# A change to a kernel

A Trainium2 kernel in Tile for eight cores. Each change is traced through the code before it is run; then its result is given, and at the end why.

## The inputs

From the reference program:

~~~python
kernel_name = 'mk_seq_postln_d1_jaxref_r4_73cf97'
~~~

The reference program's inputs, by name, type and shape, before any split over the cores:

~~~text
L0_attn_hidden_states: bfloat16 [2, 1024, 512]
L0_attn_Wq: bfloat16 [512, 2048]
L0_attn_Wk: bfloat16 [512, 2048]
L0_attn_Wv: bfloat16 [512, 2048]
L0_attn_Wo: bfloat16 [2048, 512]
L0_ffn_w_router: bfloat16 [512]
L0_ffn_wq: bfloat16 [512, 2048]
L0_ffn_bq: bfloat16 [2048]
L0_ffn_wk: bfloat16 [512, 1024]
L0_ffn_bk: bfloat16 [1024]
L0_ffn_wv: bfloat16 [512, 1024]
L0_ffn_bv: bfloat16 [1024]
L0_ffn_wo: bfloat16 [2048, 512]
L0_ffn_w_gate: bfloat16 [512, 2048]
L0_ffn_w_up: bfloat16 [512, 2048]
L0_ffn_w_down: bfloat16 [2048, 512]
L0_ffn_ln1_w: bfloat16 [512]
L0_ffn_ln2_w: bfloat16 [512]
~~~

## The kernel

This version passes the check below.

~~~python
import numpy as np
import concourse.bass as bass
from concourse import mybir
BF = mybir.dt.bfloat16
F16 = mybir.dt.float16
F32 = mybir.dt.float32
U32 = mybir.dt.uint32
ACT = mybir.ActivationFunctionType
ALU = mybir.AluOpType
AX = mybir.AxisListType
ALL = ("core_a", "core_b", "hbm")
def input_shard_spec():
    return {
        "L0_attn_Wq": (None, ALL),
        "L0_attn_Wk": (None, ALL),
        "L0_attn_Wv": (None, ALL),
        "L0_ffn_wq": (None, ALL),
        "L0_ffn_bq": (ALL,),
        "L0_ffn_wk": (None, ALL),
        "L0_ffn_bk": (ALL,),
        "L0_ffn_wv": (None, ALL),
        "L0_ffn_bv": (ALL,),
    }
def _tables():
    pos = np.arange(1024, dtype=np.float32)
    inv = (1.0 / 10000.0 ** (np.arange(0, 128, 2, dtype=np.float32) / np.float32(128))).astype(np.float32)
    ang = (pos[:, None] * inv[None, :]).astype(np.float32)
    cs = np.concatenate([np.cos(ang)] * 2 + [np.sin(ang)] * 2, axis=1).reshape(8, 128, 256)
    tok = (np.arange(8)[:, None, None] * 128 + np.arange(128)[None, :, None] + np.array([0, 1024])[None, None, :])
    r, q = np.arange(8)[:, None], np.arange(8)[None, :]
    thr = np.where(q < r, 1e-37, np.where(q == r, -3e38, 0.0)).astype(np.float32)
    thr = np.broadcast_to(thr[:, None, :], (8, 128, 8)).copy()
    own = np.where(np.arange(128)[:, None] < np.arange(128)[None, :], 1e-37, 0.0)
    return cs.astype(np.float16), tok.astype(np.float16), thr, own
def kernel(tc, ins, outs):
    import ml_dtypes
    nc = tc.nc
    out = outs[0]
    x = ins["L0_attn_hidden_states"]
    G8 = [list(range(8))]
    SC = 128.0 ** -0.5
    cs_np, tok_np, thr_np, own_np = _tables()
    cs_d = nc.inline_tensor(cs_np, name="cs_table")
    tok_d = nc.inline_tensor(tok_np, name="tok_table")
    thr_d = nc.inline_tensor(thr_np, name="thr_table")
    thro_d = nc.inline_tensor(own_np.astype(ml_dtypes.bfloat16), name="own_table")
    eye = np.eye(128, dtype=np.float32)
    eyeb_d = nc.inline_tensor(eye.astype(ml_dtypes.bfloat16), name="eye_bf")
    eyeh_d = nc.inline_tensor(eye.astype(np.float16), name="eye_h")
    eyef_d = nc.inline_tensor(eye, name="eye_f")
    iota_d = nc.inline_tensor(np.broadcast_to(np.arange(128, dtype=np.float16), (128, 128)).copy(), name="iota_f")
    corner = np.zeros((128, 384), np.float32)
    corner[64:, 0:64] = -1e30
    corner[:64, 320:384] = -1e30
    corner_d = nc.inline_tensor(corner.astype(ml_dtypes.bfloat16), name="corner")
    neg_d = nc.inline_tensor((eye * -1e30).astype(ml_dtypes.bfloat16), name="neg_eye")
    selm = np.zeros((128, 2, 128), np.float16)
    selm[0, 0, :] = 1.0
    selm[1:3, 1, :] = 1.0
    selm_d = nc.inline_tensor(selm, name="selm")
    nc.scalar.preload_act_table_set("natural_log_exp_and_others")
    with tc.sbuf_pool(name="w", bufs=1) as wp, tc.psum_pool(name="ps", bufs=2) as pp:
        pid = nc.sync.partition_id()
        def load(shape, dt, name, src, eng=None):
            t = wp.tile(shape, dt, name=name)
            (eng or nc.sync).dma_start(out=t[:], in_=src)
            return t
        idle = wp.tile([128, 512], BF, name="idle", tag="to0")
        nc.vector.memset(idle[:], 0.0)
        xx = wp.tile([128, 8192], BF, name="xx", tag="big")
        x0 = xx[:, 0:4096].rearrange("p (t d) -> p t d", d=512)
        xT0 = xx[:, 4096:8192].rearrange("p (k t) -> p k t", t=1024)
        x0v = x[0, :, :].rearrange("(t p) d -> p t d", p=128)
        nc.sync.dma_start(out=x0[:, 0:2, :], in_=x0v[:, 0:2, :])
        eyeb = load([128, 128], BF, "eyeb", eyeb_d[:, :])
        wqkv = [wp.tile([128, 4, 256], BF, name=f"w{nm}_sb") for nm in "qkv"]
        def loadw(i, eng):
            nm = ("L0_attn_Wq", "L0_attn_Wk", "L0_attn_Wv")[i]
            eng.dma_start(out=wqkv[i][:], in_=ins[nm].rearrange("(k p) n -> p k n", p=128))
        nc.sync.dma_start(out=x0[:, 2:4, :], in_=x0v[:, 2:4, :])
        loadw(0, nc.sync)
        loadw(1, nc.sync)
        nc.sync.dma_start(out=x0[:, 4:6, :], in_=x0v[:, 4:6, :])
        nc.sync.dma_start(out=x0[:, 6:8, :], in_=x0v[:, 6:8, :])
        loadw(2, nc.sync)
        cornerb = load([128, 384], BF, "cornerb", corner_d[:, :])
        nege = load([128, 128], BF, "nege", neg_d[:, :])
        eyeh = load([128, 128], F16, "eyeh", eyeh_d[:, :])
        xr = load([128, 2, 512], BF, "xr", x[:, bass.ds(pid * 128, 128), :].rearrange("b p d -> p b d"))
        cst = load([128, 256], F16, "cst", cs_d[bass.ds(pid, 1), :, :].rearrange("a p d -> (a p) d"))
        tok = load([128, 2], F16, "tok", tok_d[bass.ds(pid, 1), :, :].rearrange("a p d -> (a p) d"))
        wo_sb = wp.tile([128, 16, 512], BF, name="wo_sb")
        thr = load([128, 8], F32, "thr", thr_d[bass.ds(pid, 1), :, :].rearrange("a p r -> (a p) r"))
        thro = load([128, 128], BF, "thro", thro_d[:, :])
        eyef = load([128, 128], F32, "eyef", eyef_d[:, :])
        iota = load([128, 128], F16, "iota", iota_d[:, :])
        selt = load([128, 2, 128], F16, "selt", selm_d[:, :, :])
        wr = load([128, 512], BF, "wr", ins["L0_ffn_w_router"][:].partition_broadcast(128))
        ln_bf = wp.tile([128, 2, 4], BF, name="ln_bf")
        nc.sync.dma_start(out=ln_bf[:, 0, :], in_=ins["L0_ffn_ln1_w"].rearrange("(k p) -> p k", p=128))
        nc.sync.dma_start(out=ln_bf[:, 1, :], in_=ins["L0_ffn_ln2_w"].rearrange("(k p) -> p k", p=128))
        fin_w = wp.tile([128, 4, 512], BF, name="fin_w", tag="t4")
        nc.sync.dma_start(out=fin_w[:, :, 0:256], in_=ins["L0_ffn_wq"].rearrange("(k p) n -> p k n", p=128))
        nc.sync.dma_start(out=fin_w[:, :, 256:384], in_=ins["L0_ffn_wk"].rearrange("(k p) n -> p k n", p=128))
        nc.sync.dma_start(out=fin_w[:, :, 384:512], in_=ins["L0_ffn_wv"].rearrange("(k p) n -> p k n", p=128))
        bias_r = wp.tile([1, 384], BF, name="bias_r")
        nc.sync.dma_start(out=bias_r[:, 0:256], in_=ins["L0_ffn_bq"][:].unsqueeze(0))
        nc.sync.dma_start(out=bias_r[:, 256:384], in_=ins["L0_ffn_bk"][:].unsqueeze(0))
        bv_bf = wp.tile([128, 1], BF, name="bv_bf")
        nc.sync.dma_start(out=bv_bf[:], in_=ins["L0_ffn_bv"].rearrange("(h p) -> p h", p=128))
        fwo_sb = wp.tile([128, 16, 512], BF, name="fwo_sb")
        wg_sb = wp.tile([128, 4, 2048], BF, name="wg_sb")
        wd_sb = wp.tile([128, 16, 512], BF, name="wd_sb")
        def pieces(dst, nm, pat):
            src = ins[nm].rearrange(pat, p=128)
            n = dst.shape[1] // 4
            return [(dst[:, n * i : n * (i + 1), :], src[:, n * i : n * (i + 1), :]) for i in range(4)]
        bulk = pieces(wo_sb, "L0_attn_Wo", "(h p) n -> p h n") + pieces(fwo_sb, "L0_ffn_wo", "(h p) n -> p h n")
        bulk += pieces(wg_sb, "L0_ffn_w_gate", "(k p) n -> p k n") + pieces(wd_sb, "L0_ffn_w_down", "(h p) n -> p h n")
        def wait_for(d, inst):
            tc.add_manual_dep(
                d.ins,
                inst.ins.name,
                mybir.DependencyInfo(mybir.DependencyClass.Sync, mybir.DependencyReason.DATA),
                reason="bulk transfers leave the queues free for the exchanges",
            )
        def load_after(inst, n):
            for _ in range(n):
                dst, src = bulk.pop(0)
                wait_for(nc.sync.dma_start(out=dst, in_=src), inst)
        def behind(inst, prev):
            if prev is not None:
                tc.add_manual_dep(
                    inst.ins,
                    prev.ins.name,
                    mybir.DependencyInfo(mybir.DependencyClass.NoSync, mybir.DependencyReason.DATA),
                    reason="issue order",
                )
        ones_f = wp.tile([128, 128], F32, name="ones_f")
        nc.gpsimd.memset(ones_f[:], 1.0)
        ones_h = wp.tile([128, 1], F16, name="ones_h")
        nc.gpsimd.memset(ones_h[:], 1.0)
        mean_h = wp.tile([128, 128], F16, name="mean_h")
        nc.gpsimd.memset(mean_h[:], 1.0 / 512.0)
        eps5 = wp.tile([128, 1], F32, name="eps5")
        nc.gpsimd.memset(eps5[:], 1e-5)
        epsq = wp.tile([128, 1], F32, name="epsq")
        nc.gpsimd.memset(epsq[:], 0.25e-5)
        eps6 = wp.tile([128, 1], F32, name="eps6")
        nc.gpsimd.memset(eps6[:], 1e-6)
        ext = wp.tile([128, 2, 128], F16, name="ext")
        nc.gpsimd.memset(ext[:], 0.0)
        nc.gpsimd.tensor_copy(ext[:, :, 0], tok[:])
        ln_f = wp.tile([128, 2, 4], F32, name="ln_f")
        nc.gpsimd.tensor_copy(ln_f[:], ln_bf[:])
        bv_f = wp.tile([128, 1], F32, name="bv_f")
        nc.gpsimd.tensor_copy(bv_f[:], bv_bf[:])
        w7 = wp.tile([128, 4, 640], F16, name="w7")
        lnq = wp.tile([128, 4], F32, name="lnq")
        nc.gpsimd.tensor_scalar_mul(lnq[:], ln_f[:, 0, :], SC)
        for k in range(4):
            nc.gpsimd.tensor_scalar_mul(w7[:, k, 0:256], fin_w[:, k, 0:256], lnq[:, k : k + 1])
            nc.gpsimd.tensor_scalar_mul(w7[:, k, 256:384], fin_w[:, k, 256:384], ln_f[:, 0, k : k + 1])
            nc.gpsimd.tensor_scalar_mul(w7[:, k, 512:640], fin_w[:, k, 384:512], ln_f[:, 0, k : k + 1])
        nc.gpsimd.tensor_scalar_mul(w7[:, :, 384:448], w7[:, :, 320:384], -1.0)
        nc.gpsimd.tensor_copy(w7[:, :, 448:512], w7[:, :, 256:320])
        brow = wp.tile([128, 512], F16, name="brow")
        nc.gpsimd.memset(brow[:], 0.0)
        nc.gpsimd.tensor_scalar_mul(brow[0:1, 0:256], bias_r[:, 0:256], SC)
        nc.gpsimd.tensor_copy(brow[0:1, 256:384], bias_r[:, 256:384])
        nc.gpsimd.tensor_scalar_mul(brow[0:1, 384:448], brow[0:1, 320:384], -1.0)
        nc.gpsimd.tensor_copy(brow[0:1, 448:512], brow[0:1, 256:320])
        wsum = wp.tile([128, 1], F32, name="wsum")
        minus = wp.tile([128, 1], F16, name="minus")
        nc.gpsimd.tensor_scalar_mul(minus[:], eyeh[:, 0:1], -1.0)
        xT1 = wp.tile([128, 8, 4, 128], BF, name="xT1")
        rh = [[wp.tile([128, 8, 128], F16, name=f"rh{b}{h}") for h in range(2)] for b in range(2)]
        sall = [wp.tile([128, 8, 1], F32, name=f"sall{b}") for b in range(2)]
        rx = [wp.tile([128, 8, 64], F16, name=f"rx{b}") for b in range(2)]
        rxe = [wp.tile([128, 8, 48], F16, name=f"rxe{b}") for b in range(2)]
        hall = [wp.tile([128, 8, 64], F16, name=f"hall{b}") for b in range(2)]
        call = [wp.tile([128, 8, 96], F16, name=f"call{b}") for b in range(2)]
        ra = wp.tile([128, 8, 2, 2, 16], F16, name="ra")
        tall = [wp.tile([128, 8, 512], BF, name=f"tall{b}") for b in range(2)]
        fin_all = wp.tile([128, 2, 512], BF, name="fin_all")
        idx_all = wp.tile([128, 2], F32, name="idx_all")
        def ps(tag, shape, dt=F32):
            return pp.tile(shape, dt, name=f"ps_{tag}", tag=tag)
        shared = [xT1[:], fin_all[:], idx_all[:], ra[:]]
        for b in range(2):
            shared += [rh[b][0][:], rh[b][1][:], sall[b][:], rx[b][:], rxe[b][:], hall[b][:], call[b][:], tall[b][:]]
        with tc.collective(replica_groups=G8, shared_outs=shared, sems=20) as cc:
            sems = list(cc.sems)
            order = tc.manual_schedule(engines={mybir.EngineType.PE, mybir.EngineType.DVE, mybir.EngineType.Activation})
            order.__enter__()
            def exchange(dst, src, **kw):
                s = sems.pop()
                n = cc.remote_dma_broadcast_einops(dst, src, remote_sem=s, **kw)
                sent = cc.last_trigger
                cc.wait_inc(s, n, acquire=[dst])
                return sent
            def allgather(dst, src, pat="R p f -> S p R f", **kw):
                return exchange(dst, src, repeat=pat, **kw)
            def alltoall(dst, src):
                return exchange(dst, src, rearrange="R p S f -> S p R f")
            def xpose(t):
                pt = ps("A" if t % 2 else "B", [128, 4, 128], BF)
                for k in range(4):
                    nc.tensor.transpose(pt[:, k, :], x0[:, t, k * 128 : (k + 1) * 128], eyeb[:])
                if t % 2:
                    nc.scalar.activation(xT0[:, :, t * 128 : (t + 1) * 128], pt[:], ACT.Copy)
                else:
                    nc.vector.tensor_copy(xT0[:, :, t * 128 : (t + 1) * 128], pt[:])
            QT = [[wp.tile([128, 1024], F16, name=f"QT{b}{h}", tag=f"QT{h}") for h in range(2)] for b in range(2)]
            KT = [[wp.tile([128, 1024], F16, name=f"KT{b}{h}", tag=f"KT{h}") for h in range(2)] for b in range(2)]
            V = [wp.tile([128, 8, 256], F16, name=f"V{b}") for b in range(2)]
            def xcols(b, k, t0, t1):
                if b == 0:
                    return xT0[:, k, t0 * 128 : t1 * 128]
                return xT1[:, t0:t1, k, :] if t1 - t0 > 1 else xT1[:, t0, k, :]
            def proj(dst, w_sb, b, h, scale, c, gate=None):
                pq = ps("A", [128, 512])
                for k in range(4):
                    m = nc.tensor.matmul(pq[:], w_sb[:, k, h * 128 : (h + 1) * 128], xcols(b, k, 4 * c, 4 * c + 4), start=(k == 0), stop=(k == 3))
                    if k == 0:
                        behind(m, gate)
                nc.scalar.activation(dst[:, c * 512 : (c + 1) * 512], pq[:], ACT.Copy, scale=scale)
            def projV(b, t2, gate=None):
                pv = ps("A", [128, 2, 256])
                for u in range(2):
                    for k in range(4):
                        t = 2 * t2 + u
                        m = nc.tensor.matmul(pv[:, u, :], xcols(b, k, t, t + 1), wqkv[2][:, k, :], start=(k == 0), stop=(k == 3))
                        if u == 0 and k == 0:
                            behind(m, gate)
                nc.scalar.activation(V[b][:, 2 * t2 : 2 * t2 + 2, :], pv[:], ACT.Copy)
            def warm(n, tag="A", cols=512, src=None):
                w = ps(tag, [128, 512])
                src = wo_sb[:, 0, :] if src is None else src
                for _ in range(n):
                    nc.tensor.matmul(w[:, 0:cols], src[:, 0:128], src[:, 0:cols], start=True, stop=True)
            class Pair:
                pass
            def scores(b, h, i0):
                o = Pair()
                o.b, o.h, o.i0, o.rng, o.p, o.sm = b, h, i0, [], [], []
                banks = []
                for i in (i0, i0 + 1):
                    lo, hi = max(0, i - 1), min(7, i + 1)
                    n = hi - lo + 1
                    off = lo - (i - 1)
                    o.rng.append((i, lo, n, off))
                    s = ps("S", [128, 384])
                    banks.append(s)
                    a, e = off * 128, (off + n) * 128
                    nc.tensor.matmul(s[:, a:e], QT[b][h][:, i * 128 : (i + 1) * 128], KT[b][h][:, lo * 128 : (hi + 1) * 128], start=True, stop=True)
                for (i, lo, n, off), s in zip(o.rng, banks):
                    a, e = off * 128, (off + n) * 128
                    nmx = wp.tile([128, 1], F32, name="nmx", bufs=4)
                    sn = wp.tile([128, 384], F32, name="sn", bufs=3)
                    nc.vector.tensor_tensor_reduce(sn[:, a:e], s[:, a:e], cornerb[:, a:e], -1.0, 3e38, ALU.add, ALU.min, nmx[:])
                    p = wp.tile([128, 384], F16, name="p", bufs=4)
                    sm = wp.tile([128, 1], F32, name="sm", bufs=4)
                    nc.scalar.activation(p[:, a:e], sn[:, a:e], ACT.Exp, bias=nmx[:], scale=-1.0, accum_out=sm[:])
                    o.p.append(p)
                    o.sm.append(sm)
                return o
            def normalise(o):
                for (i, lo, n, off), p, sm in zip(o.rng, o.p, o.sm):
                    a, e = off * 128, (off + n) * 128
                    rs = wp.tile([128, 1], F32, name="rs", bufs=4)
                    nc.vector.reciprocal(rs[:], sm[:])
                    nc.vector.tensor_scalar_mul(p[:, a:e], p[:, a:e], rs[:])
            def transposes(o):
                o.tp = ps("T", [128, 2, 384], F16)
                for (i, lo, n, off), p in zip(o.rng, o.p):
                    for c in range(n):
                        c0 = (off + c) * 128
                        o.last = nc.tensor.transpose(o.tp[:, i - o.i0, c0 : c0 + 128], p[:, c0 : c0 + 128], eyeh[:])
            def probs(o, eng):
                o.pT = wp.tile([128, 768], F16, name="pT", bufs=3)
                a = o.rng[0][3] * 128
                e = 384 + (o.rng[1][3] + o.rng[1][2]) * 128
                tpf = o.tp[:].rearrange("p u f -> p (u f)")
                if eng == "both":
                    nc.vector.tensor_copy(o.pT[:, a:384], tpf[:, a:384])
                    nc.scalar.activation(o.pT[:, 384:e], tpf[:, 384:e], ACT.Copy)
                elif eng == "dve":
                    nc.vector.tensor_copy(o.pT[:, a:e], tpf[:, a:e])
                else:
                    nc.scalar.activation(o.pT[:, a:e], tpf[:, a:e], ACT.Copy)
            def values(o, av):
                for i, lo, n, off in o.rng:
                    for c in range(n):
                        c0 = (i - o.i0) * 384 + (off + c) * 128
                        nc.tensor.matmul(av[:, (i % 4) * 128 : (i % 4 + 1) * 128], V[o.b][:, lo + c, o.h * 128 : (o.h + 1) * 128], o.pT[:, c0 : c0 + 128], start=(c == 0), stop=(c == n - 1))
            def Q(b, h, c):
                return lambda: proj(QT[b][h], wqkv[0], b, h, SC, c)
            def K(b, h, c):
                return lambda: proj(KT[b][h], wqkv[1], b, h, 1.0, c)
            def Vp(b, t2):
                return lambda: projV(b, t2)
            z = [wp.tile([128, 512], F16, name=f"z{b}") for b in range(2)]
            cr = [wp.tile([128, 1], F32, name=f"cr{b}") for b in range(2)]
            sc = [wp.tile([128, 1], F32, name=f"sc{b}") for b in range(2)]
            xsT = wp.tile([128, 4, 2, 16], F32, name="xsT")
            hown = wp.tile([128, 2, 64], F16, name="hown")
            cow = wp.tile([128, 2, 6, 16], F16, name="cow")
            qx = [wp.tile([128, 2, 2, 128], F16, name=f"qx{b}") for b in range(2)]
            kx = [wp.tile([128, 2, 2, 128], F16, name=f"kx{b}") for b in range(2)]
            ga = wp.tile([128, 8, 2, 2, 16], F16, name="ga")
            fv = [wp.tile([128, 128], F16, name=f"fv{b}") for b in range(2)]
            Y = [None, None]
            def wo_part(b, h, g0=0, g1=8):
                if h == 0 and g0 == 0:
                    Y[b] = ps("A", [128, 512])
                    nc.tensor.matmul(Y[b][:], eyeb[:], xr[:, b, :], start=True, stop=False)
                for g in range(g0, g1):
                    m = nc.tensor.matmul(Y[b][:], rh[b][h][:, g, :], wo_sb[:, 2 * g + h, :], start=False, stop=(h == 1 and g == 7))
                return m
            lnst = {}
            def score_stats(b):
                y = Y[b]
                st = wp.tile([128, 6], F32, name="st")
                mv = wp.tile([128, 2], F32, name="mv")
                nc.vector.bn_stats(st[:], y[:])
                nc.vector.bn_aggr(mv[:], st[:])
                rstd = wp.tile([128, 1], F32, name="rstd")
                nc.scalar.activation(rstd[:], mv[:, 1:2], ACT.Ln, bias=eps5[:])
                nc.scalar.activation(rstd[:], rstd[:], ACT.Exp, scale=-0.5)
                lnst[b] = mv, rstd
            def score_send(b):
                y, (mv, rstd) = Y[b], lnst[b]
                yw = wp.tile([128, 1], F32, name="yw")
                junk = wp.tile([128, 512], BF, name="junk", tag="sn", bufs=3)
                nc.vector.scalar_tensor_tensor(junk[:], y[:], 1.0, wr[:], ALU.mult, ALU.mult, accum_out=yw[:])
                t0 = wp.tile([128, 1], F32, name="t0")
                nc.vector.tensor_scalar(t0[:], mv[:, 0:1], wsum[:], yw[:], ALU.mult, ALU.subtract)
                nc.vector.scalar_tensor_tensor(sc[b][:], t0[:], -1.0, rstd[:], ALU.mult, ALU.mult)
                allgather(sall[b][:], sc[b][:])
            def score_rows(b):
                y, (mv, rstd) = Y[b], lnst[b]
                nmr = wp.tile([128, 1], F32, name="nmr")
                nc.vector.scalar_tensor_tensor(nmr[:], mv[:, 0:1], -1.0, rstd[:], ALU.mult, ALU.mult)
                nc.scalar.activation(z[b][:], y[:], ACT.Identity, bias=nmr[:], scale=rstd[:])
                nc.vector.tensor_copy(ext[:, b, 1:2], sc[b][:])
                nc.vector.tensor_sub(ext[:, b, 2:3], sc[b][:], ext[:, b, 1:2])
                nc.vector.tensor_scalar(cr[b][:], mv[:, 1:2], rstd[:], rstd[:], ALU.mult, ALU.mult)
                nc.scalar.activation(cr[b][:], cr[b][:], ACT.Ln, bias=epsq[:])
                nc.scalar.activation(cr[b][:], cr[b][:], ACT.Exp, scale=-0.5)
            tos = {}
            def make_rows(b):
                tos[b] = wp.tile([128, 512], BF, name="to", tag=f"to{b}")
                nc.scalar.activation(tos[b][:], z[b][:], ACT.Copy, scale=cr[b][:])
            def spread_rows(b):
                return allgather(tall[b][:], tos[b][:])
            def store_rows(b, inst):
                d = nc.sync.dma_start(out=out[b, :, :].rearrange("(r p) f -> p r f", p=128), in_=tall[b][:])
                wait_for(d, inst)
            srs = [wp.tile([128, 128], F32, name=f"srs{b}", tag="srs") for b in range(2)]
            gms = {}
            POOL_R = (6, 7)
            dgs = {}
            def own_diag(b):
                dgs[b] = wp.tile([128, 128], F32, name="dg")
                nc.vector.tensor_scalar_mul(dgs[b][:], eyef[:], sc[b][:])
            def own_row(b):
                srow = ps("B", [128, 128])
                nc.tensor.matmul(srow[:], ones_f[:], dgs[b][:], start=True, stop=True)
                nc.scalar.activation(srs[b][:], srow[:], ACT.Copy)
            def compare(b):
                gms[b] = wp.tile([128, 9, 128], F16, name="gm", tag="t4") if b == 0 else gms[0]
                gm = gms[b]
                nc.vector.scalar_tensor_tensor(gm[:, 8, :], srs[b][:], sc[b][:], thro[:], ALU.subtract, ALU.is_lt)
                for r in range(8):
                    eng = nc.gpsimd if r in POOL_R else nc.vector
                    gms["last"] = eng.tensor_scalar(gm[:, r, :], srs[b][:], sall[b][:, r, :], thr[:, r : r + 1], ALU.subtract, ALU.is_lt)
            sel = wp.tile([128, 128], F16, name="sel")
            def rank(b):
                rk = ps("B", [128, 1])
                for n, r in enumerate((8, 0, 1, 2, 3, 4, 5, 6, 7)):
                    nc.tensor.matmul(rk[:], gms[b][:, r, :], ones_h[:], start=(n == 0), stop=(n == 8))
                nc.vector.tensor_scalar(sel[:], iota[:], rk[:], None, ALU.is_equal)
            gxt = {}
            def gather_x(b):
                gxt[b] = gx_t = wp.tile([128, 896], F16, name="gx", tag=f"KT{b}")
                gx = gx_t[:, 0:512].rearrange("p (s k c) -> p s k c", s=8, k=4)
                for u in range(2):
                    g = ps("T", [128, 2, 128])
                    for k in (0, 1):
                        nc.tensor.matmul(g[:, k, :], z[b][:, (2 * u + k) * 128 : (2 * u + k + 1) * 128], sel[:], start=True, stop=True)
                    gv = g[:].rearrange("p k (s c) -> p s k c", c=16)
                    if u == 0 or b == 0:
                        nc.scalar.activation(gx[:, :, 2 * u : 2 * u + 2, :], gv, ACT.Copy)
                    else:
                        nc.vector.tensor_copy(gx[:, :, 2:4, :], gv)
                return alltoall(rx[b][:], gx.rearrange("p s k c -> p s (k c)"))
            def gather_e(b):
                ge = gxt[b][:, 512:896].rearrange("p (s k c) -> p s k c", s=8, k=3)
                g = ps("T", [128, 3, 128])
                for k, lhs in enumerate((ext[:, b, :], cst[:, 0:128], cst[:, 128:256])):
                    nc.tensor.matmul(g[:, k, :], lhs, sel[:], start=True, stop=True)
                gv = g[:].rearrange("p k (s c) -> p s k c", c=16)
                if b == 0:
                    nc.scalar.activation(ge, gv, ACT.Copy)
                else:
                    nc.vector.tensor_copy(ge, gv)
                alltoall(rxe[b][:], ge.rearrange("p s k c -> p s (k c)"))
            sqs = {}
            def own_slots(b):
                xs = ps("A", [128, 64])
                for r in range(8):
                    nc.tensor.matmul(xs[:], eyeh[:], rx[b][:, r, :], start=(r == 0), stop=(r == 7))
                nc.scalar.activation(hown[:, b, :], xs[:], ACT.Copy)
                allgather(hall[b][:], hown[:, b, :])
                sqs[b] = wp.tile([128, 64], F16, name="sqo")
                nc.scalar.activation(sqs[b][:], xs[:], ACT.Square)
            def own_rows(b):
                ms = ps("T", [128, 16])
                for k in range(4):
                    nc.tensor.matmul(ms[:], mean_h[:], sqs[b][:, k * 16 : (k + 1) * 16], start=(k == 0), stop=(k == 3))
                lnm = wp.tile([128, 16], F32, name="lnm")
                nc.scalar.activation(lnm[:], ms[:], ACT.Ln, bias=eps6[:])
                xe = ps("T", [128, 48])
                for r in range(8):
                    nc.tensor.matmul(xe[:], eyeh[:], rxe[b][:, r, :], start=(r == 0), stop=(r == 7))
                co = cow[:, b]
                rro = wp.tile([128, 16], F32, name="rro")
                nc.vector.tensor_copy(co[:, 5, :], xe[:, 0:16])
                nc.scalar.activation(rro[:], lnm[:], ACT.Exp, scale=-0.5)
                nc.scalar.activation(co[:, 3, :], lnm[:], ACT.Exp, scale=0.5)
                nc.scalar.activation(co[:, 4, :], lnm[:], ACT.Exp, scale=-0.5)
                nc.vector.tensor_mul(co[:, 0:2, :], xe[:, 16:48].rearrange("p (j c) -> p j c", c=16), rro[:].unsqueeze(1).broadcast_to([128, 2, 16]))
                nc.vector.scalar_tensor_tensor(co[:, 2, :], xe[:, 16:32], -1.0, rro[:], ALU.mult, ALU.mult)
                allgather(call[b][:], co.rearrange("p j c -> p (j c)"))
            mk = [wp.tile([128, 128], BF, name=f"mk{b}") for b in range(2)]
            class Qkv:
                def __init__(self, b):
                    self.b, self.H, self.C = b, hall[b], call[b]
                    self.nk = 128 * (b + 1)
                    self.res, self.rs, self.pT = {}, {}, {}
                def project(self, i0, i1):
                    if i0 == 0:
                        self.pq = ps("A" if self.b else "S", [128, 4, 128])
                    for i in range(i0, i1):
                        for k in range(4):
                            nc.tensor.matmul(self.pq[:, i, :], w7[:, k, i * 128 : (i + 1) * 128], self.H[:, :, k * 16 : (k + 1) * 16], start=(i == 0 and k == 0), stop=False)
                def start(self):
                    self.hT = wp.tile([128, 4, 128], F16, name="hT", bufs=2)
                    self.eT = wp.tile([128, 2, 128], F16, name="eT", bufs=2)
                    nc.scalar.activation(self.hT[:].rearrange("p k (r c) -> p k r c", c=16), self.H[:].rearrange("p r (k c) -> p k r c", c=16), ACT.Copy)
                def tokens(self, prev):
                    behind(nc.gpsimd.tensor_copy(self.eT[:].rearrange("p j (r c) -> p j r c", c=16), self.C[:, :, 64:96].rearrange("p r (j c) -> p j r c", c=16)), prev)
                def keys(self):
                    b = self.b
                    nc.tensor.matmul(pkey[:, b * 128 : (b + 1) * 128], selt[:, 0, :], self.eT[:, 1, :], start=True, stop=True)
                    nc.tensor.matmul(pkey[:, 256 + 2 * b : 257 + 2 * b], self.eT[:, 1, :], minus[:], start=True, stop=True)
                    nc.tensor.matmul(pkey[:, 257 + 2 * b : 258 + 2 * b], self.eT[:, 0, :], eyeh[:, 0:1], start=True, stop=True)
                def mask(self):
                    b = self.b
                    nc.scalar.activation(mk[b][:], pkey[:, b * 128 : (b + 1) * 128], ACT.Relu, bias=col[:, 2 * b : 2 * b + 1])
                def bias(self):
                    for i in range(4):
                        nc.tensor.matmul(self.pq[:, i, :], brow[:, i * 128 : (i + 1) * 128], self.C[:, :, 48:64], start=False, stop=(i == 3))
                def vals(self):
                    for k in range(4):
                        nc.tensor.matmul(pv[:, self.b, :], self.hT[:, k, :], w7[:, k, 512:640], start=(k == 0), stop=(k == 3))
                def vals_out(self):
                    nc.scalar.activation(fv[self.b][:], pv[:, self.b, :], ACT.Copy, scale=col[:, 2 * self.b + 1 : 2 * self.b + 2])
                def rope(self):
                    b = self.b
                    pk = self.pq[:, 2:4, :].rearrange("p i (r c) -> p i r c", c=16)
                    for j in range(2):
                        cs = self.C[:, :, j * 16 : (j + 2) * 16].rearrange("p r (j c) -> p j r c", c=16)
                        nc.vector.tensor_mul(kx[b][:, j].rearrange("p i (r c) -> p i r c", c=16), pk, cs)
                    cs = self.C[:, :, 0:32].rearrange("p r (j c) -> p j r c", c=16)
                    for h in range(2):
                        q = self.pq[:, h, :].rearrange("p (r c) -> p r c", c=16).unsqueeze(1).broadcast_to([128, 2, 8, 16])
                        nc.vector.tensor_mul(qx[b][:, h].rearrange("p j (r c) -> p j r c", c=16), q, cs)
                def score(self, h):
                    b, nk = self.b, self.nk
                    s = ps("A" if b else "S", [128, 256])
                    o = b * 128
                    for j in range(2):
                        for u in range(2):
                            nc.tensor.matmul(s[:, o : o + 128], qx[b][:, h, j, :], kx[b][:, j, u, :], start=(j == 0 and u == 0), stop=False)
                    if b == 1:
                        for j in range(2):
                            for u in range(2):
                                nc.tensor.matmul(s[:, 0:128], qx[b][:, h, j, :], kx[0][:, j, u, :], start=False, stop=False)
                    nc.tensor.matmul(s[:, o : o + 128], nege[:], mk[b][:], start=False, stop=True)
                    nmx = wp.tile([128, 1], F32, name="fnmx", bufs=4)
                    nc.vector.tensor_reduce(nmx[:], s[:, 0:nk], axis=AX.X, op=ALU.max, negate=True)
                    p = wp.tile([128, 256], F16, name="fp", bufs=4)
                    sm = wp.tile([128, 1], F32, name="fsm", bufs=4)
                    nc.scalar.activation(p[:, 0:nk], s[:, 0:nk], ACT.Exp, bias=nmx[:], accum_out=sm[:])
                    self.res[h] = (p, sm)
                def inverse(self, h):
                    self.rs[h] = wp.tile([128, 1], F32, name="frs", bufs=4)
                    nc.vector.reciprocal(self.rs[h][:], self.res[h][1][:])
                def norm(self, h):
                    p, sm = self.res[h]
                    nc.vector.tensor_scalar_mul(p[:, 0 : self.nk], p[:, 0 : self.nk], self.rs[h][:])
                def turn(self, h0, h1, eng):
                    b, nk = self.b, self.nk
                    tp = ps("T", [128, (h1 - h0) * nk], F16)
                    self.pT[h0] = wp.tile([128, 256], F16, name="fpT", bufs=4)
                    for c in range(b + 1):
                        for h in range(h0, h1):
                            o = (c * (h1 - h0) + h - h0) * 128
                            nc.tensor.transpose(tp[:, o : o + 128], self.res[h][0][:, c * 128 : (c + 1) * 128], eyeh[:])
                    if eng == "act":
                        nc.scalar.activation(self.pT[h0][:], tp[:], ACT.Copy)
                    else:
                        nc.vector.tensor_copy(self.pT[h0][:], tp[:])
                def av(self, h0, h1, tag, eng):
                    b, n = self.b, (h1 - h0) * 128
                    av = ps(tag, [128, n])
                    for c in range(b + 1):
                        nc.tensor.matmul(av[:], fv[c][:], self.pT[h0][:, c * n : (c + 1) * n], start=(c == 0), stop=(c == b))
                    gv = ga[:, :, b, h0:h1, :]
                    avv = av[:].rearrange("p (h s c) -> p s h c", s=8, c=16)
                    if eng == "act":
                        nc.scalar.activation(gv, avv, ACT.Identity, bias=bv_f[:])
                    else:
                        nc.vector.tensor_scalar_add(gv, avv, bv_f[:])
            slots = [(b, h, i0) for b in range(2) for h in range(2) for i0 in (0, 2, 4, 6)]
            warm(11, "S", 256, idle[:])
            for t in range(4):
                xpose(t)
            warm(3, "S", 256, idle[:])
            Q(0, 0, 0)()
            K(0, 0, 0)()
            for t in range(4, 8):
                xpose(t)
            o = {0: scores(*slots[0])}
            Q(0, 0, 1)()
            K(0, 0, 1)()
            normalise(o[0])
            pt = ps("T", [128, 4, 128], BF)
            for k in range(4):
                nc.tensor.transpose(pt[:, k, :], xr[:, 1, k * 128 : (k + 1) * 128], eyeb[:])
            xT1o = wp.tile([128, 512], BF, name="xT1o", tag="to0")
            ev = nc.vector.tensor_copy(xT1o[:], pt[:].rearrange("p k t -> p (k t)"))
            allgather(xT1[:].rearrange("p r k t -> p r (k t)"), xT1o[:])
            load_after(ev, 2)
            fill = [
                [Vp(0, 0), Vp(0, 1)],
                [Vp(0, 2), Q(0, 1, 0)],
                [K(0, 1, 0), Vp(0, 3)],
                [K(0, 1, 1), Q(0, 1, 1)],
                [Q(1, 0, 0)],
                [K(1, 0, 0)],
                [K(1, 0, 1), Vp(1, 0)],
                [Vp(1, 1), Q(1, 0, 1)],
                [Q(1, 1, 0)],
                [Vp(1, 2), K(1, 1, 0)],
                [Vp(1, 3), K(1, 1, 1)],
                [Q(1, 1, 1)],
                [lambda: wo_part(0, 0, 0, 4), lambda: wo_part(0, 0, 4, 6)],
                [lambda: wo_part(0, 0, 6, 8), lambda: wo_part(0, 1, 0, 4)],
                [lambda: wo_part(0, 1, 4, 8)],
                [lambda: wo_part(1, 0, 0, 4), lambda: wo_part(1, 0, 4, 6)],
            ]
            chain = {
                14: lambda: score_stats(0),
                15: lambda: score_rows(0),
            }
            nload = [2, 2, 2, 1, 1, 2, 2, 1, 0, 2, 2, 1, 0, 0, 0, 0]
            state = {}
            def finish_values(m):
                b, h, i0 = slots[m]
                if i0 == 0:
                    state["aT"] = wp.tile([128, 8, 128], F16, name="aT", bufs=2)
                if i0 % 4 == 0:
                    state["av"] = ps("B", [128, 512])
                values(o[m], state["av"])
            def evac_values(m):
                b, h, i0 = slots[m]
                if i0 % 4 == 2:
                    q4 = (i0 // 4) * 4
                    avv = state["av"][:].rearrange("p (a f) -> p a f", f=128)
                    if m >= 9:
                        nc.vector.tensor_copy(state["aT"][:, q4 : q4 + 2, :], avv[:, 0:2, :])
                        nc.scalar.activation(state["aT"][:, q4 + 2 : q4 + 4, :], avv[:, 2:4, :], ACT.Copy)
                    else:
                        nc.vector.tensor_copy(state["aT"][:, q4 : q4 + 4, :], avv)
                if i0 == 6:
                    alltoall(rh[b][h][:], state["aT"][:])
            for n in range(16):
                if n < 15:
                    o[n + 1] = scores(*slots[n + 1])
                fs = fill[n]
                fs[0]()
                if n > 0:
                    finish_values(n - 1)
                transposes(o[n])
                if n > 0:
                    evac_values(n - 1)
                probs(o[n], "both" if n >= 10 else "dve" if n % 2 else "act")
                if n < 15:
                    normalise(o[n + 1])
                if n == 4:
                    wu_t = wp.tile([128, 8192], BF, name="wu_t", tag="big")
                    wu_sb = wu_t[:].rearrange("p (k n) -> p k n", k=4)
                    bulk.extend(pieces(wu_sb, "L0_ffn_w_up", "(k p) n -> p k n"))
                if n == 6:
                    nc.vector.reduce_sum(wsum[:], wr[:], axis=AX.X)
                for fn in fs[1:]:
                    fn()
                if n == 15:
                    score_send(0)
                    own_diag(0)
                    finish_values(15)
                    evac_values(15)
                if n in chain:
                    chain[n]()
                load_after(o[n].last, nload[n])
            assert not bulk
            wo_part(1, 0, 6, 8)
            warm(7, "S")
            own_row(0)
            compare(0)
            wo_part(1, 1)
            score_stats(1)
            score_send(1)
            own_diag(1)
            rank(0)
            warm(8, "S")
            own_row(1)
            score_rows(1)
            compare(1)
            behind(gather_x(0), gms["last"])
            warm(6, "S")
            gather_e(0)
            rank(1)
            make_rows(0)
            warm(2, "S")
            gather_x(1)
            gather_e(1)
            own_slots(0)
            make_rows(1)
            warm(3, "S")
            own_rows(0)
            warm(2, "S", 256)
            q0 = Qkv(0)
            q1 = Qkv(1)
            own_slots(1)
            q0.start()
            q0.project(0, 1)
            own_rows(1)
            q0.project(1, 4)
            q0.bias()
            q1.start()
            q1.project(0, 4)
            q1.bias()
            q0.rope()
            sent = spread_rows(0)
            sent = spread_rows(1)
            q0.tokens(sent)
            q1.tokens(sent)
            for b in range(2):
                behind(nc.gpsimd.tensor_copy(xsT[:, :, b, :], hown[:, b, :].rearrange("p (k c) -> p k c", c=16)), sent)
            pkey = ps("T", [128, 260])
            col = wp.tile([128, 4], F32, name="col")
            q0.keys()
            q1.keys()
            nc.scalar.activation(col[:], pkey[:, 256:260], ACT.Copy)
            q0.mask()
            q1.mask()
            pv = ps("B", [128, 2, 128])
            q0.vals()
            q1.vals()
            q0.vals_out()
            q1.vals_out()
            q1.rope()
            q0.score(0)
            q0.score(1)
            q1.score(0)
            q0.inverse(0)
            q1.score(1)
            q0.norm(0)
            q0.inverse(1)
            q1.inverse(0)
            q0.norm(1)
            q1.norm(0)
            q1.inverse(1)
            q0.turn(0, 2, "dve")
            q1.norm(1)
            q1.turn(0, 1, "act")
            q0.av(0, 2, "B", "act")
            q1.turn(1, 2, "dve")
            q1.av(0, 1, "B", "act")
            q1.av(1, 2, "S", "dve")
            alltoall(ra[:].rearrange("p r b h c -> p r (b h c)"), ga[:].rearrange("p s b h c -> p s (b h c)"))
            ix = ps("T", [16, 2])
            for b in range(2):
                nc.tensor.matmul(ix[:, b : b + 1], cow[:, b, 5, :], eyeh[:, 0:1], start=True, stop=True)
            ixs = wp.tile([16, 2], F32, name="ixs")
            nc.scalar.activation(ixs[:], ix[:], ACT.Copy)
            allgather(idx_all[:], ixs[:], "R p f -> S (R p) f")
            gs = ps("T", [128, 2, 16])
            nc.tensor.matmul(gs[:], selt[:, 1, :], cow[:, :, 5, :], start=True, stop=True)
            gt = wp.tile([128, 32], F32, name="gt")
            nc.scalar.activation(gt[:], gs[:].rearrange("p b c -> p (b c)"), ACT.Exp, scale=-1.0)
            warm(6, "S", 256)
            nc.vector.tensor_scalar_add(gt[:], gt[:], 1.0)
            nc.vector.reciprocal(gt[:], gt[:])
            idx_u = wp.tile([128, 2], U32, name="idx_u")
            nc.vector.tensor_copy(idx_u[:], idx_all[:])
            xsf = xsT[:].rearrange("p k b c -> p k (b c)")
            xo = ps("B", [128, 4, 2, 16])
            nc.tensor.matmul(xo[:], eyeh[:], hown[:].rearrange("p b (k c) -> p k b c", c=16), start=True, stop=False)
            for k in range(4):
                for hh in range(16):
                    m = nc.tensor.matmul(xo[:, k], fwo_sb[:, hh, k * 128 : (k + 1) * 128], ra[:, hh // 2, :, hh % 2, :], start=False, stop=(k == 3 and hh == 15))
            for b in range(2):
                store_rows(b, m)
            warm(2, "S", 256)
            xof = xo[:].rearrange("p k b c -> p k (b c)")
            h2 = wp.tile([128, 4, 32], F16, name="h2")
            nc.vector.tensor_mul(h2[:], xof, ln_f[:, 1, :].unsqueeze(2).broadcast_to([128, 4, 32]))
            sq2 = wp.tile([128, 4, 32], F16, name="sq2")
            nc.scalar.activation(sq2[:], xof, ACT.Square)
            hm = wp.tile([128, 16, 32], F16, name="hm")
            pgu, sg = {}, {}
            def gate_up(q, c0=0, c1=8):
                if c0 == 0:
                    pgu[q] = ps("A" if q % 2 else "S", [128, 8, 32])
                for c in range(c0, c1):
                    w = wg_sb if c < 4 else wu_sb
                    col = (4 * q + c % 4) * 128
                    for k in range(4):
                        nc.tensor.matmul(pgu[q][:, c, :], w[:, k, col : col + 128], h2[:, k, :], start=(k == 0), stop=(k == 3))
            def silu(q):
                gu = wp.tile([128, 4, 32], F32, name="gu", bufs=2)
                nc.vector.tensor_mul(gu[:], pgu[q][:, 0:4, :], rr2[:].unsqueeze(1).broadcast_to([128, 4, 32]))
                sg[q] = wp.tile([128, 4, 32], F32, name="sg", bufs=2)
                nc.scalar.activation(sg[q][:], gu[:], ACT.Silu)
            def product(q):
                nc.vector.tensor_mul(hm[:, 4 * q : 4 * q + 4, :], sg[q][:], pgu[q][:, 4:8, :])
            for q in range(4):
                if q == 0:
                    gate_up(0, 0, 3)
                    ms2 = ps("T", [128, 32])
                    for k in range(4):
                        nc.tensor.matmul(ms2[:], mean_h[:], sq2[:, k, :], start=(k == 0), stop=(k == 3))
                    rr2 = wp.tile([128, 32], F32, name="rr2")
                    nc.scalar.activation(rr2[:], ms2[:], ACT.Ln, bias=eps6[:])
                    nc.scalar.activation(rr2[:], rr2[:], ACT.Exp, scale=-0.5)
                    nc.scalar.preload_act_table_set("silu_and_others")
                    xd = wp.tile([128, 4, 32], F32, name="xd")
                    nc.vector.tensor_sub(xd[:], xof, xsf)
                    nc.vector.tensor_mul(xd[:], xd[:], gt[:].unsqueeze(1).broadcast_to([128, 4, 32]))
                    xg = wp.tile([128, 4, 32], F16, name="xg")
                    nc.vector.scalar_tensor_tensor(xg[:], xsf, 2.0, xd[:], ALU.mult, ALU.add)
                    gate_up(0, 3, 8)
                else:
                    gate_up(q)
                silu(q)
                if q > 0:
                    product(q - 1)
            product(3)
            nc.scalar.preload_act_table_set("natural_log_exp_and_others")
            dn = [ps("B", [128, 2, 32]) for _ in range(2)]
            for q in range(4):
                for k in range(4):
                    for c in range(4 * q, 4 * q + 4):
                        nc.tensor.matmul(dn[k // 2][:, k % 2, :], wd_sb[:, c, k * 128 : (k + 1) * 128], hm[:, c, :], start=(c == 0 and k % 2 == 0), stop=(c == 15 and k % 2 == 1))
            gr = wp.tile([128, 32], F32, name="gr")
            nc.vector.tensor_mul(gr[:], gt[:], rr2[:])
            fp = [ps("T", [32, 2, 128]) for _ in range(2)]
            for k in range(4):
                nc.tensor.matmul(fp[k // 2][:, k % 2, :], xg[:, k, :], eyeh[:], start=(k % 2 == 0), stop=False)
            fT = wp.tile([128, 4, 32], F16, name="fT", tag="sel")
            for u in range(2):
                nc.vector.tensor_mul(fT[:, 2 * u : 2 * u + 2, :], dn[u][:], gr[:].unsqueeze(1).broadcast_to([128, 2, 32]))
                for k in range(2 * u, 2 * u + 2):
                    nc.tensor.matmul(fp[u][:, k % 2, :], fT[:, k, :], eyeh[:], start=False, stop=(k % 2 == 1))
            fst = wp.tile([32, 2, 6], F32, name="fst")
            fmv = wp.tile([32, 2], F32, name="fmv")
            for u in range(2):
                nc.vector.bn_stats(fst[:, u, :], fp[u][:].rearrange("p k f -> p (k f)"))
            nc.vector.bn_aggr(fmv[:], fst[:])
            frs = wp.tile([32, 1], F32, name="frstd")
            nc.scalar.activation(frs[:], fmv[:, 1:2], ACT.Ln, bias=eps5[0:32, :])
            nc.scalar.activation(frs[:], frs[:], ACT.Exp, scale=-0.5)
            fob = wp.tile([32, 512], BF, name="fob")
            fnm = wp.tile([32, 1], F32, name="fnm")
            nc.vector.scalar_tensor_tensor(fnm[:], fmv[:, 0:1], -1.0, frs[:], ALU.mult, ALU.mult)
            nc.scalar.activation(fob[:, 256:512], fp[1][:].rearrange("p k f -> p (k f)"), ACT.Identity, bias=fnm[:], scale=frs[:])
            nc.vector.tensor_scalar(fob[:, 0:256], fp[0][:].rearrange("p k f -> p (k f)"), fmv[:, 0:1], frs[:], ALU.subtract, ALU.mult)
            allgather(fin_all[:], fob[:], "R (b p) f -> S (R p) b f", sizes={"b": 2, "p": 16})
            of = out[:, :, :].rearrange("b t f -> (b t) f")
            puts = [
                nc.gpsimd.indirect_dma_start(out=of, out_offset=bass.IndirectOffsetOnAxis(ap=idx_u[:, b : b + 1], axis=0), in_=fin_all[:, b, :], in_offset=None)
                for b in range(2)
            ]
            order.__exit__(None, None, None)
            tc.declare_no_dep(puts[1].ins, puts[0].ins, reason="the row numbers of the two batches are disjoint")
~~~

## The check

Each version is built for the chip and then run in the instruction-level simulator with its race detector on. The run must end, and the outputs must be finite and agree with the reference within bounds. A version can fail by a data race, a semaphore race, a deadlock, NaN or inf, wrong values, a read of memory that it has not written, or a refusal by the build. The simulator fills memory that was never written with NaN and refuses most reads of bytes that still belong to an earlier tile. Tile gives a tile its slot at its first write; tiles of one tag take their slots in the order in which the code first writes them, while other ready work may be reordered; a deadlock over slots is found when the kernel is built.

## Change 1, to the kernel above

~~~diff
--- before.py
+++ after.py
@@ -557,15 +557,11 @@
                 [Vp(1, 2), K(1, 1, 0)],
                 [Vp(1, 3), K(1, 1, 1)],
                 [Q(1, 1, 1)],
-                [lambda: wo_part(0, 0, 0, 4), lambda: wo_part(0, 0, 4, 6)],
-                [lambda: wo_part(0, 0, 6, 8), lambda: wo_part(0, 1, 0, 4)],
-                [lambda: wo_part(0, 1, 4, 8)],
-                [lambda: wo_part(1, 0, 0, 4), lambda: wo_part(1, 0, 4, 6)],
+                [lambda: wo_part(0, 0, 0, 4)],
+                [lambda: wo_part(0, 0, 4, 8)],
+                [lambda: wo_part(1, 0, 0, 4)],
+                [lambda: wo_part(1, 0, 4, 8)],
             ]
-            chain = {
-                14: lambda: score_stats(0),
-                15: lambda: score_rows(0),
-            }
             nload = [2, 2, 2, 1, 1, 2, 2, 1, 0, 2, 2, 1, 0, 0, 0, 0]
             state = {}
             def finish_values(m):
@@ -609,22 +605,21 @@
                 for fn in fs[1:]:
                     fn()
                 if n == 15:
-                    score_send(0)
-                    own_diag(0)
                     finish_values(15)
                     evac_values(15)
-                if n in chain:
-                    chain[n]()
                 load_after(o[n].last, nload[n])
             assert not bulk
-            wo_part(1, 0, 6, 8)
-            warm(7, "S")
+            wo_part(0, 1)
+            score_stats(0)
+            wo_part(1, 1)
+            score_send(0)
+            own_diag(0)
+            score_stats(1)
+            score_rows(0)
+            score_send(1)
+            own_diag(1)
             own_row(0)
             compare(0)
-            wo_part(1, 1)
-            score_stats(1)
-            score_send(1)
-            own_diag(1)
             rank(0)
             warm(8, "S")
             own_row(1)
~~~

### Trace

Step 1, the diff hunk by hunk.
- Hunk 1 rewrites `fill[12..15]`: `wo_part(0, 0, ...)` over n=12 and 13, `wo_part(1, 0, ...)` over n=14 and 15. It touches `Y[0]` and `Y[1]` (PSUM tag "A"), `rh[0][0]`, `rh[1][0]` and `wo_sb`. It also deletes `chain`, which ran `score_stats(0)` at n=14 and `score_rows(0)` at n=15.
- Hunk 2, inside the loop, removes `score_send(0)`, `own_diag(0)` and the `chain` dispatch.
- Hunk 2, after the loop, removes `wo_part(1, 0, 6, 8)` and `warm(7, "S")`. It writes the order: `wo_part(0, 1)`, `score_stats(0)`, `wo_part(1, 1)`, `score_send(0)`, `own_diag(0)`, `score_stats(1)`, `score_rows(0)`, `score_send(1)`, `own_diag(1)`, `own_row(0)`, `compare(0)`, `rank(0)`. This touches, among others, the SBUF tags "st", "mv", "rstd", "yw", "t0", "nmr", "sn", "dg" and "srs", PSUM "A" and "B", and two exchange semaphores.

Step 2, coverage of the accumulation. For `Y[0]`: n=12 creates the tile, adds `xr` by the matmul with `start=True`, then g=0..3 with h=0; n=13 adds g=4..7; after the loop `wo_part(0, 1)` adds g=0..7 with h=1, the last with `stop=(h == 1 and g == 7)`. That is 1 + 16 matmuls. For `Y[1]`: n=14 creates it with g=0..3, n=15 adds g=4..7, and `wo_part(1, 1)` adds h=1. No term is lost or doubled, and only the first matmul of each group clears the bits.

Step 3, PSUM tag "A" with `bufs=2`. The last "A" tile before is `Q(1, 1, 1)` at n=11, copied out by its own activation. Then come `Y[0]` at n=12 and `Y[1]` at n=14. Do they share a bank? Two slots hold two tiles, each of 512 fp32, which is one full 2 KiB bank. The next "A" tile is `xs` in `own_slots(0)`, written after `score_rows(0)` and `score_rows(1)` in the code. No bank is wanted early.

Step 4, is `rh[1][0]` there for `wo_part(1, 0, 0, 4)` at n=14? `evac_values(m)` with m=11 has slot (1, 0, 6), so `i0 == 6` and `alltoall(rh[1][0][:], ...)` is issued in trip n=12. The exchange carries `cc.wait_inc(s, n, acquire=[dst])`, so the matmul at n=14 waits for it. Does the exchange wait on TensorE work after n=14? Its source `aT` was filled from `finish_values(11)` and earlier. Every core sends in trip 12, so the wait is met. `rh[0][1]` comes from m=7 in trip 8. `rh[1][1]` comes from m=15, sent in trip 15 ahead of `wo_part(1, 1)`.

Step 5, semaphores. `sems=20` and `exchange` pops one per call. The calls are xT1 1, rh 4, sall 2, rx 2, rxe 2, hall 2, call 2, tall 2, ra 1, idx_all 1, fin_all 1, in total 20. Only the position of `allgather(sall[0]...)` among them moves, and it moves alike on all cores.

Step 6, names before reads. `lnst[0]` is set by `score_stats(0)` before `score_send(0)` and `score_rows(0)` read it. `sc[0]` is written by `score_send(0)` before `own_diag(0)`, and `dgs[0]` before `own_row(0)`. `wsum` is written at n=6. `chain` has no reader left. `sall[0]` is sent before `compare(0)`. Each is in order.

Step 7, slots of the statistics tiles. The pool is opened as `tc.sbuf_pool(name="w", bufs=1)`. In `score_stats` the lines are `st = wp.tile([128, 6], F32, name="st")`, `mv = wp.tile([128, 2], F32, name="mv")` and `rstd = wp.tile([128, 1], F32, name="rstd")`, with no `bufs=` and no `tag=`. Calls for b=0 and b=1 therefore share one tag each, with one slot. The second `mv` can be written only once the first has been released, and the release depends on all accessors of the first.

Question: who reads `mv` of b=0, and when? `lnst[b] = mv, rstd` keeps it. The readers are the `Ln` activation in `score_stats(0)`, then `t0` and `sc[0]` in `score_send(0)`, and then `score_rows(0)`: `nmr` from `mv[:, 0:1]` and `rstd`, the `z[0]` activation with `scale=rstd[:]`, and `cr[0]` from `mv[:, 1:2]` and `rstd`.

Old order: `score_rows(0)` in trip 15, then `score_stats(1)` after the loop. All readers come first and the slot is free when it is wanted.

New order on VectorE: `bn_stats`/`bn_aggr` of b=0, `junk`, `t0`, `sc[0]`, `dg[0]`, `bn_stats` of b=1, `bn_aggr` into `mv` of b=1, and only then `nmr` and `cr[0]` of `score_rows(0)`. For `st` the single slot is free, since `bn_aggr` of b=0 was its last reader. For `mv` it is not: `bn_aggr(mv[:], st[:])` of b=1 needs a slot whose holder has readers still to come on the same engine.

Step 8, can those later readers move ahead? The code enters `tc.manual_schedule(engines={PE, DVE, Activation})` before this section and exits at the end. That call's name and engine set say that VectorE and ScalarE keep the written order there; its body is not printed. In that order `bn_aggr` of b=1 waits for the release of `mv` of b=0, the release waits for `nmr` and `cr[0]`, and these stand behind `bn_aggr` of b=1 on VectorE. The circle closes.

The same holds for `rstd` on ScalarE: the `Ln` into `rstd` of b=1 stands before the `z[0]` activation, which reads `rstd` of b=0. Two tags give the same circle, independent of timing and data.

Step 9, the other single-slot tags. For "dg", `own_diag(1)` now stands before `own_row(0)`, whose matmul reads `dg` of b=0. The writer is VectorE and the reader TensorE; that matmul needs `dg` of b=0 and a "B" bank, and nothing later on VectorE. Trip 15's `state["av"]` is the last "B" tile before it and has been copied out. So VectorE would wait for TensorE without a circle of its own. For "yw" and "t0", `score_send(0)` finishes reading before `score_send(1)` writes. "nmr" of b=0 is read before `score_rows(1)` writes. "srs" of b=1 is written in `own_row(1)`, after `compare(0)`. "sn" has three slots, and the `junk` tiles follow all the `scores` calls.

Step 10, weighing. The accumulation, the exchanges and the PSUM banks hold. The one fault is the move of `score_stats(1)` in front of `score_rows(0)` while `mv` and `rstd` have one slot each. The slot rule keeps the second tile from overwriting the first, so stale or wrong values are not the expected form. The scheduler would be left with VectorE and ScalarE both stuck on a slot that only later work on those engines frees. The forecast is a deadlock over slots, found while the kernel is built. The remaining doubt is whether the unprinted scheduler could lift `score_rows(0)` ahead.

Verdict before the run: it deadlocks (chance of passing: 5 in 100).

### Result

The version deadlocked.

~~~text
concourse.bass_interp.DeadlockException: Deadlock detected!
Tile mv_1198 (needed by I-1200, InstBNStatsAggregate from kernel.py::327) is waiting for a slot of tag 'mv' (without tag= or offset=, a tile's tag is its name) of pool 'w' (bufs=1); all of that tag's slots are held by mv_1173.
If the tiles on a line above must be live at the same time, raise bufs= for their tag or give some of them another tag.
Core 0, ins I-1202, InstActivation from kernel.py::329 deadlocked waiting for instruction I-1200, InstBNStatsAggregate from kernel.py::327 to complete in instruction I-1202
Core 0, ins I-1203, InstActivation from kernel.py::330 deadlocked waiting for instruction I-1202, InstActivation from kernel.py::329 to complete in instruction I-1203
Core 0, ins I-1205, InstTensorScalarPtr from kernel.py::344 deadlocked waiting for instruction I-1200, InstBNStatsAggregate from kernel.py::327 to start in instruction I-1205
Core 0, ins I-1206, InstActivation from kernel.py::345 deadlocked waiting for instruction I-1205, InstTensorScalarPtr from kernel.py::344 to complete in instruction I-1206
Core 0, ins I-1206, InstActivation from kernel.py::345 deadlocked waiting for instruction I-1203, InstActivation from kernel.py::330 to start in instruction I-1206
Core 0, ins I-1207, InstTensorCopy from kernel.py::346 deadlocked waiting for instruction I-1205, InstTensorScalarPtr from kernel.py::344 to start in instruction I-1207
Core 0, ins I-1208, InstTensorTensor from kernel.py::347 deadlocked waiting for instruction I-1207, InstTensorCopy from kernel.py::346 to complete in instruction I-1208
Core 0, ins I-1209, InstTensorScalarPtr from kernel.py::348 deadlocked waiting for instruction I-1208, InstTensorTensor from kernel.py::347 to start in instruction I-1209
Core 0, ins I-1210, InstActivation from kernel.py::349 deadlocked waiting for instruction I-1209, InstTensorScalarPtr from kernel.py::348 to complete in instruction I-1210
Core 0, ins I-1210, InstActivation from concourse/k
~~~

## Trying a fix

Steps 7 and 8 found this fault: mv_1198 is the `mv` that I-1200, `bn_aggr` of b=1, must write, and mv_1173 is that of b=0, still read by `score_rows(0)`. Step 8's `rstd` needs the same second slot.

~~~diff
--- before.py
+++ after.py
@@ -323,8 +323,8 @@
                 y = Y[b]
                 st = wp.tile([128, 6], F32, name="st")
-                mv = wp.tile([128, 2], F32, name="mv")
+                mv = wp.tile([128, 2], F32, name="mv", bufs=2)
                 nc.vector.bn_stats(st[:], y[:])
                 nc.vector.bn_aggr(mv[:], st[:])
-                rstd = wp.tile([128, 1], F32, name="rstd")
+                rstd = wp.tile([128, 1], F32, name="rstd", bufs=2)
                 nc.scalar.activation(rstd[:], mv[:, 1:2], ACT.Ln, bias=eps5[:])
                 nc.scalar.activation(rstd[:], rstd[:], ACT.Exp, scale=-0.5)
~~~

Only two batches exist, so two slots let both `mv` and both `rstd` live while `score_rows(0)` stands behind `score_stats(1)`. The extra space is a few bytes per partition before padding. The single `dg` slot stays: `own_diag(1)` waits for the `own_row(0)` matmul, which needs nothing later on VectorE. `srs` likewise waits only for `compare(0)`. A slot circle hidden by the cut message is the main remaining risk, and it looks small. Chance of passing: 91 in 100.

The patched version passed the check.

The run confirms that two slots each for `mv` and `rstd` are enough for the new order, and that `dg` and `srs` hide no circle with their single slots; the patched version was not run on a chip. The patch cures the fault and adds no ordering. It keeps all of the change and gives up 12 bytes per partition before padding. No run tested the `rstd` line alone, so its need rests on the code.

## Why change 1 failed

The rule that decides the case is that a tag of the pool opened with `bufs=1` holds one live tile unless its tiles carry a `bufs=` of their own, and the next tile of that tag gets the slot only after the last use of the first. The pool line and the allocations in `score_stats` bring it in. Before the change `score_rows(0)` ran in trip 15 through `chain`, ahead of `score_stats(1)`, and that order protected the same lines.

On a chip. The build stops while the instructions are being ordered, so no program exists and nothing reaches a chip.

The trace in hindsight. The forecast was right. Step 7 decided it by listing the readers of the first `mv` against the new VectorE order, and step 8 closed the circle. The `rstd` circle named in step 8 follows from the code, but no printed line of the message, which is cut off, names it. Step 8 rested on the unprinted body of `manual_schedule`; the deadlock message settles that `score_rows(0)` was not lifted ahead. The count of 20 exchanges in step 5 and the 17 matmuls per `Y` tile in step 2 recount correctly. Step 9 is right that "dg" alone makes no circle: the patched version passed with its single slot. Step 7 is loose in one place: it lists `sc[0]` and the `z[0]` activation under the readers of `mv`, but both read `rstd` and not `mv`. The readers that close the circle on `mv`, `nmr` and `cr[0]`, are named rightly, so the verdict stands.

To carry over. When a change interleaves two calls of a helper under a manual schedule, list every tile the first call leaves live and find the second call's first write to its tag. With one slot that write waits for the first tile's last use, which is a deadlock only if that use must itself come after the write, by the written order of an engine or through a chain of waits. Then the tag needs another slot, some of its tiles another tag, or the calls another order; "dg" shows that a wait without such a circle is harmless.
